# Transformer layer with self-attention, cross-attention and top-two routed expert feed-forward

A Trainium2 kernel in Tile, and a series of changes to it. Each change is traced through the code, then its result is given.

The kernel handles 32 sequences in eight groups of four and traces its work slot by slot: `put` and `put_late` list the calls of a slot, and one loop runs from the smallest slot to the largest. Each group is normalised, projected, attended over itself and over a context, then routed; its rows go by indirect DMA to `xslots`, from which the expert stage fetches blocks. Under `tc.manual_schedule(engines=IN_ORDER)` the PE, DVE and Activation queues keep the order of the code. Tiles share slots by tag: `xn`, `xr` and `xnT` have one, `pj` has two PSUM banks, `x` has five. A tile takes its slot at its first write and frees it when all its accessors are done, so a later tile that takes the same slot waits for the earlier tile's last reader.

## The inputs

The reference program's inputs, by name, type and shape:

~~~text
x: float32 [32, 112, 256]
ctx_1024: float32 [32, 375, 256]
L0_attn_W_qkv: float32 [256, 768]
L0_attn_W_out: float32 [256, 256]
L0_xattn_Wq: float32 [256, 256]
L0_xattn_Wkv: float32 [256, 512]
L0_xattn_Wo: float32 [256, 256]
L0_xattn_rel_bias: float32 [32, 16]
L0_ffn_router_w: float32 [8, 256]
L0_ffn_gate_w: float32 [8, 256, 512]
L0_ffn_gate_b: float32 [8, 512]
L0_ffn_up_w: float32 [8, 256, 512]
L0_ffn_up_b: float32 [8, 512]
L0_ffn_down_w: float32 [8, 512, 256]
L0_ffn_down_b: float32 [8, 256]
~~~

## The kernel

This version passes the check below. Parts that the changes do not touch are left out, as marked.

~~~python
from contextlib import ExitStack
from functools import partial
import numpy as np
import concourse.bass as bass
import concourse.tile as tile
from concourse import mybir
from concourse.masks import make_identity
from concourse._compat import with_exitstack
F32 = mybir.dt.float32
I32 = mybir.dt.int32
AF = mybir.ActivationFunctionType
ALU = mybir.AluOpType
AX = mybir.AxisListType
PSUM = bass.MemoryType.PSUM
DRAM = bass.MemoryType.DRAM
B, S, D = 32, 112, 256
H, DH = 16, 16
K = 375
WINDOW = 64
NBUCKET = 32
E, FF = 8, 512
P = 128
GB = 4
NG = B // GB
GT = GB * S
KC = 125
NKC = K // KC
NC2 = D // P
NFC = FF // P
NREL = S + K - 1
MASKED = -1.0e30
FAR = 3.0e38
EPS = 1e-5
NX = 5
NWARM = 24
LAG = 4
CAP = B * S
EARLY = 6
NFIRST = 10
NPAIR = 14
NHALF = 15
NT = NPAIR + NHALF
NB = 2 * NPAIR + NHALF
TOK = B * S
ROW = D + 1 + E
NONE = E * CAP
IN_ORDER = {mybir.EngineType.PE, mybir.EngineType.DVE, mybir.EngineType.Activation}
FILLS = 28
WROW = NC2 * FF * 2 + NFC * D + 2 * NFC
def _bucket(rel):
    n = abs(rel)
    starts = (12, 16, 23, 32, 46, 64, 91)
    b = n if n < 8 else 8 + sum(n >= s for s in starts)
    return b + (16 if rel > 0 else 0)
def _one_hot_buckets():
    t = np.zeros((NBUCKET, NREL), np.float32)
    for j in range(NREL):
        t[_bucket(K - 1 - j), j] = 1.0
    return t
def _head_parity():
    odd = (np.arange(P) // DH) % 2
    return np.stack([1 - odd, odd], 1).astype(np.float32)
# ... lines 63 to 80 left out
):
    nc = tc.nc
    const = ctx.enter_context(tc.tile_pool(name="const", bufs=1))
    resid = ctx.enter_context(tc.tile_pool(name="resid", bufs=1))
    slots = ctx.enter_context(tc.tile_pool(name="slots", bufs=1, space=DRAM))
    xs = {}
    taken = resid.tile([P, E], F32, name="taken")
    xslots = slots.tile([NONE + 1, ROW], F32, name="xslots")
    def load_x(g):
        xs[g] = resid.tile([S, GB, D], F32, tag="x", name=f"x{g}", bufs=NX)
        nc.sync.dma_start(xs[g], x[g * GB:(g + 1) * GB].rearrange("b s d -> s b d"))
    load_x(0)
    ident = const.tile([P, P], F32, name="ident")
    make_identity(nc, ident)
    par = const.tile([P, 2], F32, name="par")
    nc.sync.dma_start(par, parity)
    loose = {}
    def pool_order():
        traced = nc.cur_bb.bb.instructions
        mark, before_these, these, group = traced[-1], [], [], None
        def queue():
# ... lines 102 to 106 left out
            for ins in traced[k:]:
# ... lines 108 to 113 left out
                for other in before_these:
                    tc.add_manual_dep(
# ... lines 116 to 122 left out
    keep = ctx.enter_context(tc.tile_pool(name="keep", bufs=1))
    small = ctx.enter_context(tc.tile_pool(name="small", bufs=3))
    dram = ctx.enter_context(tc.tile_pool(name="dram", bufs=1, space=DRAM))
    ps_sc = ctx.enter_context(tc.tile_pool(name="ps_sc", bufs=4, space=PSUM))
    ps_tr = ctx.enter_context(tc.tile_pool(name="ps_tr", bufs=2, space=PSUM))
    ps_pj = ctx.enter_context(tc.tile_pool(name="ps_pj", bufs=2, space=PSUM))
    def whole(name, shape, pattern, base=0, channel=0):
        i = keep.tile(shape, I32, tag="whole", name=f"{name}_i")
        nc.gpsimd.iota(i, pattern=pattern, base=base, channel_multiplier=channel)
        f = keep.tile(shape, F32, name=name)
        nc.gpsimd.tensor_copy(f, i)
        return f
    def over(v, shape, axis):
        return v.unsqueeze(axis).to_broadcast(shape)
    def row_of(ap):
        return bass.IndirectOffsetOnAxis(ap=ap, axis=0)
    with ExitStack() as att, ExitStack() as own_att:
        wpool = att.enter_context(tc.tile_pool(name="wpool", bufs=1))
        one = att.enter_context(tc.tile_pool(name="one", bufs=1))
        two = att.enter_context(tc.tile_pool(name="two", bufs=2))
        selfp = own_att.enter_context(tc.tile_pool(name="selfp", bufs=1, side="right"))
        def weight(name, ap, n, pool=wpool):
            t = pool.tile([P, NC2, n], F32, tag=name, name=name)
            nc.sync.dma_start(t, ap.rearrange("(c p) n -> p c n", p=P))
            return t
        w_qkv_sb = weight("w_qkv_sb", w_qkv, 3 * D, selfp)
        w_out_sb = weight("w_out_sb", w_out, D, selfp)
        hot = two.tile([NBUCKET, NREL], F32, tag="ct", name="hot")
        nc.sync.dma_start(hot, one_hot)
        rb = wpool.tile([NBUCKET, H], F32, name="rb")
# ... lines 153 to 156 left out
        rw_sb = keep.tile([P, NC2, 32], F32, name="rw_sb")
        db_sb = keep.tile([64, D], F32, name="db_sb")
        gates_sb = keep.tile([S, 2, 2, 32], F32, name="gates_sb")
# ... lines 160 to 166 left out
        neghalf = keep.tile([S, GB], F32, name="neghalf")
        nc.gpsimd.memset(neghalf, -0.5)
        normed = {}
        def first_norm():
            xg = xs[0]
            st = small.tile([S, GB, nc.vector.BN_STATS_DIM], F32, tag="st", name="st_first")
            mv = small.tile([S, GB, nc.vector.BN_AGGR_DIM], F32, tag="mv", name="mv_first")
            rstd = small.tile([S, GB], F32, tag="rstd", name="rstd_first")
            shift = small.tile([S, GB], F32, tag="shift", name="shift_first")
            xn = selfp.tile([S, GB, D], F32, tag="xn", name="xn_first")
# ... lines 177 to 200 left out
        warm = ps_pj.tile([P, P], F32, tag="pj", name="warm")
# ... lines 202 to 204 left out
        wmask = selfp.tile([S, S], F32, name="wmask")
# ... lines 206 to 214 left out
        before = keep.tile([S, E, E], F32, name="before")
# ... lines 216 to 220 left out
        earlier = keep.tile([S, S], F32, name="earlier")
# ... lines 222 to 226 left out
        ones = keep.tile([S, P], F32, name="ones")
# ... lines 228 to 230 left out
        zeros = wpool.tile([P, ROW], F32, name="zeros")
# ... lines 232 to 236 left out
        bias = wpool.tile([S, H, K], F32, name="bias")
        def spread_bias():
            vps = ps_pj.tile([P, 512], F32, tag="pj", name="vps")
            nc.tensor.matmul(vps[:H, :NREL], rb, hot, start=True, stop=True)
            by_rel = two.tile([H, NREL], F32, tag="ct", name="by_rel")
            nc.vector.tensor_copy(by_rel, vps[:H, :NREL])
            by_rel_d = dram.tile([H, NREL], F32, name="by_rel_d")
# ... lines 244 to 252 left out
        def follow(ins, others, reason):
            for other in others:
                tc.add_manual_dep(
                    ins, other.name,
                    mybir.DependencyInfo(mybir.DependencyClass.Sync, mybir.DependencyReason.DATA),
                    reason=reason,
                )
        def padded(name, rows, n, pool=wpool):
            t = pool.tile([rows, n, H, 2 * DH], F32, name=name)
            nc.gpsimd.memset(t, 0.0)
            nc.gpsimd.memset(t[:, :, :, DH:DH + 1], 1.0)
            return t
        v_self = padded("v_self", S, GB, selfp)
        outs = [one.tile([P, 2, 2, NC2, P], F32, name=f"outs{i}") for i in range(2)]
        for t in outs:
            nc.gpsimd.memset(t[:, :, :, :, S:], 1.0)
        v_cross = [padded(f"v_cross{i}", KC, NKC) for i in range(2)]
        self_in, cross_q, keys, turned, avs = {}, {}, {}, {}, {}
        def norm(g, n, b2):
            xg = xs[g]
            if b2 == 0:
                normed[g, n] = (
                    small.tile([S, GB, nc.vector.BN_STATS_DIM], F32, tag="st", name=f"st{g}_{n}"),
                    small.tile([S, GB, nc.vector.BN_AGGR_DIM], F32, tag="mv", name=f"mv{g}_{n}"),
                )
            st, mv = normed[g, n]
            for b in (2 * b2, 2 * b2 + 1):
                nc.vector.bn_stats(out=st[:, b, :], in_=xg[:, b, :])
                nc.vector.bn_aggr(out=mv[:, b, :], in_=st[:, b, :])
            if b2 == 0:
                return
            rstd = small.tile([S, GB], F32, tag="rstd", name=f"rstd{g}_{n}")
            shift = small.tile([S, GB], F32, tag="shift", name=f"shift{g}_{n}")
            nc.gpsimd.tensor_scalar(rstd, mv[:, :, 1], EPS, None, op0=ALU.add)
            nc.gpsimd.tensor_tensor(rstd, rstd, neghalf, op=ALU.pow)
            nc.gpsimd.tensor_tensor(shift, mv[:, :, 0], rstd, op=ALU.mult)
            nc.gpsimd.tensor_scalar(shift, shift, -1.0, None, op0=ALU.mult)
            normed[g, n] = rstd, shift
        def scale(g, n, b2):
            if b2 == 0:
                tag, width = ("xr", ROW) if n == 3 else ("xn", D)
                pool = keep if n == 3 else selfp
                xn = pool.tile([S, GB, width], F32, tag=tag, name=f"xn{g}_{n}")
                normed[g, n] = xn, *normed[g, n]
            xn, rstd, shift = normed[g, n]
            for b in (2 * b2, 2 * b2 + 1):
                nc.scalar.activation(
                    xn[:, b, :D], xs[g][:, b, :], AF.Identity,
                    bias=shift[:, b:b + 1], scale=rstd[:, b:b + 1],
                )
            if b2 == 1:
                normed[g, n] = [xn]
        def norm_t(g, n, c):
            if c == 0:
                normed[g, n].append(keep.tile([P, NC2, GT], F32, tag="xnT", name=f"xnT{g}_{n}"))
            xn, xnT = normed[g, n]
            tp = ps_pj.tile([P, GB, S], F32, tag="pj", name=f"tp{g}_{n}_{c}")
            for b in range(GB):
                nc.tensor.transpose(tp[:, b, :], xn[:, b, c * P:(c + 1) * P], ident[:S, :S])
            nc.scalar.copy(xnT[:, c, :], tp.rearrange("p b s -> p (b s)"))
        def project(ps, w, xT):
            for k in range(NC2):
                nc.tensor.matmul(ps, w[:, k, :], xT[:, k, :], start=(k == 0), stop=(k == NC2 - 1))
        def by_parity(dst, ps, at_once=False):
            nc.scalar.mul(dst[:, 0, :], ps, par[:, 0:1])
            if at_once:
                nc.vector.tensor_scalar(dst[:, 1, :], ps, par[:, 1:2], None, op0=ALU.mult)
            else:
                nc.scalar.mul(dst[:, 1, :], ps, par[:, 1:2])
        def self_q(g, c):
            q = selfp.tile([P, GT], F32, tag=f"q_self{c}", name=f"q_self{g}_{c}")
            ps = ps_pj.tile([P, GT], F32, tag="pj", name=f"qps{g}_{c}")
            project(ps, w_qkv_sb[:, :, c * P:(c + 1) * P], normed[g, 1][1])
            nc.scalar.mul(q, ps, DH ** -0.5)
            self_in[g, c] = [q]
        def self_k(g, c):
            k = selfp.tile([P, 2, GT], F32, tag=f"k_self{c}", name=f"k_self{g}_{c}")
            ps = ps_pj.tile([P, GT], F32, tag="pj", name=f"kps{g}_{c}")
            project(ps, w_qkv_sb[:, :, D + c * P:D + (c + 1) * P], normed[g, 1][1])
            by_parity(k, ps, g == 0)
            self_in[g, c].append(k)
        def heads(v):
            return v.rearrange("q (h d) -> q h d", d=DH)
        def self_v(g, b2):
            xnT = normed[g, 1][1]
            ps = ps_pj.tile([S, 2, D], F32, tag="pj", name=f"vps{g}_{b2}")
            for i in range(2):
                b = 2 * b2 + i
                for k in range(NC2):
                    nc.tensor.matmul(
# ... lines 343 to 345 left out
            nc.scalar.copy(
                v_self[:, 2 * b2:2 * b2 + 2, :, 0:DH],
                ps.rearrange("q i (h d) -> q i h d", d=DH),
            )
        def cross_queries(g, c):
            if c == 0:
                cross_q[g] = two.tile([P, NC2, 2, GT], F32, tag="q_cross", name=f"q_cross{g}")
            ps = ps_pj.tile([P, GT], F32, tag="pj", name=f"q2ps{g}_{c}")
            project(ps, wq_sb[:, :, c * P:(c + 1) * P], normed[g, 2][1])
            by_parity(cross_q[g][:, c], ps, g == 0)
        def load_context(g, b):
            ct = two.tile([P, NC2, K], F32, tag="ct", name=f"ct{g}_{b}")
            nc.sync.dma_start(ct, ctx_t[g * GB + b].rearrange("(c p) k -> p c k", p=P))
            keys[g, b] = [ct]
        def cross_k(g, b, c):
            if c == 0:
                keys[g, b].append(two.tile([P, NC2, K], F32, tag="kT", name=f"kT{g}_{b}"))
            ct, kT = keys[g, b]
            ps = ps_pj.tile([P, K], F32, tag="pj", name=f"k2ps{g}_{b}_{c}")
            project(ps, wkv_sb[:, :, c * P:(c + 1) * P], ct)
            nc.scalar.copy(kT[:, c, :], ps)
        def cross_v(g, b, js):
            ct = keys[g, b][0]
            ps = ps_pj.tile([KC, len(js), D], F32, tag="pj", name=f"v2ps{g}_{b}_{js[0]}")
# ... lines 370 to 379 left out
        def scores(cross, selfs):
            name = "_".join(str(v) for part in (cross or (), *selfs) for v in part)
            w = two.tile([S, 4, K + S], F32, tag="w", name=f"w{name}", bufs=3)
            low = small.tile([S, 3, 4], F32, tag="low", name=f"low{name}")
            at = K if cross else 0
            sc = [ps_sc.tile([S, 512], F32, tag="sc", name=f"sc{name}_{r}") for r in range(4)]
# ... lines 386 to 428 left out
        def weigh(cross, selfs, j, w):
            n = NKC if cross else 0
            if j == 0:
                name = "_".join(str(v) for part in (cross or (), *selfs) for v in part)
                wT = two.tile([KC, NKC + 1, 4, S], F32, tag="wT", name=f"wT{name}", bufs=3)
# ... lines 434 to 440 left out
            tp = ps_tr.tile([KC, 4, S], F32, tag="tr", name=f"{kind}tr{wT.name}_{j}")
# ... lines 442 to 444 left out
        def average(half, cross, own):
            sides = [("c", cross)] * bool(cross) + [("s", own)] * bool(own)
            av = ps_pj.tile(
# ... lines 448 to 470 left out
        def divide(cross, own):
            out_t, n = avs[cross, own], bool(cross) + bool(own)
            by_q = one.tile([P, 2, 2, 8, 2 * DH], F32, tag="by_q", name=f"by_q{len(queries)}")
# ... lines 474 to 478 left out
            tot = small.tile([P, 32], F32, tag="tot_av", name=f"tot_av{len(queries)}")
# ... lines 480 to 485 left out
        def turn(cross, own):
            out_t, by_q, n = avs[cross, own], queries[cross, own], bool(cross) + bool(own)
            for i in range(n):
                nc.vector.transpose(
                    out_t[:, i, 0].rearrange("q c k -> q (c k)"),
                    by_q[:, i, :, :, 0:DH].rearrange("q p m d -> q m p d"),
                )
        def attended(cross, own):
# ... lines 494 to 496 left out
            ps = ps_pj.tile([S, len(sides), D], F32, tag="pj", name=f"ops{name}")
# ... lines 498 to 508 left out
        def logits(g):
            xnT = normed[g, 3][1]
            ps = ps_pj.tile([P, S], F32, tag="pj", name=f"lgps{g}")
            for k in range(NC2):
                for b in range(GB):
                    nc.tensor.matmul(
                        ps[32 * b:32 * b + 32, :], rw_sb[:, k, :], xnT[:, k, b * S:(b + 1) * S],
                        start=(k == 0), stop=(k == NC2 - 1),
                    )
            lT = small.tile([P, S], F32, tag="lT", name=f"lT{g}", bufs=1)
            nc.scalar.copy(lT, ps)
            probs[g] = lT
        def choose(g):
            ps = ps_pj.tile([S, GB, 32], F32, tag="pj", name=f"lg{g}")
            nc.tensor.transpose(ps.rearrange("s b e -> s (b e)"), probs[g], ident)
            lg = ps[:, :, :E]
            top = small.tile([S, GB], F32, tag="top", name=f"top{g}")
            pr = small.tile([S, GB, E], F32, tag="pr", name=f"pr{g}")
            nc.vector.tensor_reduce(top, lg, AX.X, ALU.max)
            nc.vector.tensor_tensor(
                pr, lg, top.unsqueeze(2).to_broadcast([S, GB, E]), op=ALU.subtract
            )
            nc.scalar.activation(pr, pr, AF.Exp)
            probs[g] = [pr]
        def rank(g):
            pr = probs[g][0]
            tot = small.tile([S, GB], F32, tag="tot", name=f"tot{g}")
            nc.vector.tensor_reduce(tot, pr, AX.X, ALU.add)
            nc.vector.reciprocal(tot, tot)
            nc.gpsimd.tensor_tensor(
                pr, pr, tot.unsqueeze(2).to_broadcast([S, GB, E]), op=ALU.mult
            )
            mine = pr.unsqueeze(3).to_broadcast(four)
            other = pr.unsqueeze(2).to_broadcast(four)
            gt = small.tile(four, F32, tag="gt", name=f"gt{g}", bufs=1)
            eq = small.tile(four, F32, tag="eq", name=f"eq{g}", bufs=1)
# ... lines 545 to 547 left out
        def front(g):
            pr, gt, eq = probs[g]
            nc.gpsimd.tensor_tensor(
                eq, eq, before.unsqueeze(1).to_broadcast(four), op=ALU.mult
            )
            nc.gpsimd.tensor_tensor(gt, gt, eq, op=ALU.add)
        def gate(g):
            pr, gt, _ = probs.pop(g)
            rank = small.tile([S, GB, E], F32, tag="rank", name=f"rank{g}")
            nc.vector.tensor_reduce(rank, gt, AX.X, ALU.add)
            picks = small.tile([S, 2, GB, E], F32, tag="picks", name=f"picks{g}")
            nc.gpsimd.tensor_scalar(picks[:, 0], rank, 0.5, None, op0=ALU.is_lt)
            nc.gpsimd.tensor_scalar(picks[:, 1], rank, 1.5, None, op0=ALU.is_lt)
            nc.gpsimd.tensor_tensor(pr, pr, picks[:, 1], op=ALU.mult)
            picked[g] = picks
            gates_of[g] = pr
        def weight_gates(g):
            pr = gates_of[g]
            tot2 = small.tile([S, GB], F32, tag="tot", name=f"tot2{g}")
            nc.vector.tensor_reduce(tot2, pr, AX.X, ALU.add)
            nc.gpsimd.tensor_scalar(tot2, tot2, 1e-9, None, op0=ALU.add)
            nc.vector.reciprocal(tot2, tot2)
            xn = normed[g, 3][0]
            gates = xn[:, :, D + 1:]
            nc.gpsimd.tensor_tensor(
                gates, pr, tot2.unsqueeze(2).to_broadcast([S, GB, E]), op=ALU.mult
            )
            nc.gpsimd.tensor_copy(
                gates_sb[:, :, :, :E].rearrange("s i b e -> s b i e"),
                gates.rearrange("s (b i) e -> s b i e", i=2),
            )
            nc.gpsimd.tensor_copy(xn[:, :, D], number[:, g * GB:(g + 1) * GB])
            gates_of.pop(g)
        rows_of = {}
        def count(g):
            count = ps_pj.tile([P, 2, GB * E], F32, tag="pj", name=f"count{g}")
            picks = picked[g][:, 1].rearrange("s b e -> s (b e)")
            nc.tensor.matmul(count[:S, 0, :], earlier, picks, start=True, stop=True)
            nc.tensor.matmul(count[:, 1, :], ones, picks, start=True, stop=True)
            row = small.tile([S, GB, E], F32, tag="row", name=f"row{g}")
            for b in range(GB):
                cols = slice(b * E, (b + 1) * E)
                nc.vector.tensor_tensor(
                    row[:, b, :], count[:S, 0, cols], taken[:S], op=ALU.add
                )
                nc.vector.tensor_tensor(taken, taken, count[:, 1, cols], op=ALU.add)
            rows_of[g] = row
        def address(g):
            row, picks = rows_of[g], picked.pop(g)
            part = small.tile([S, 2, GB, E], F32, tag="part", name=f"part{g}")
            at = small.tile([S, 2, GB], F32, tag="at", name=f"at{g}")
            for k in range(2):
                nc.gpsimd.tensor_tensor(part[:, k], row, picks[:, k], op=ALU.mult)
            nc.gpsimd.tensor_tensor(part[:, 1], part[:, 1], part[:, 0], op=ALU.subtract)
            nc.vector.tensor_reduce(at, part, AX.X, ALU.add)
            to = small.tile([S, 2, GB], I32, tag="to", name=f"to{g}")
            nc.vector.tensor_copy(to, at)
            rows_of[g] = to
        def send(g, b):
            to, xn = rows_of[g], normed[g, 3][0]
            for k in range(2):
                sent = nc.gpsimd.indirect_dma_start(
                    out=xslots, out_offset=bass.IndirectOffsetOnAxis(
                        ap=to[:, k, b:b + 1], axis=0),
                    in_=xn[:, b, :], in_offset=None,
                )
                tc.declare_no_dep(sent.ins, group="sent", reason="rows differ")
                tc.add_to_no_dep_group("sent", sent.ins)
                all_sent.append(sent.ins)
                loose[sent.ins.name] = "sent"
        def blank(i, after):
            n = NONE // FILLS
            part = xslots[i * n:(i + 1) * n, :].rearrange("(p n) d -> p n d", p=P)
            filled = nc.sync.dma_start(part, zeros.unsqueeze(1).to_broadcast([P, n // P, ROW]))
            follow(filled.ins, [scored[after]], "not sooner")
        turned_gates = {}
        def turn_gates(g):
            tp = ps_pj.tile([64, 2, S], F32, tag="pj", name=f"gtp{g}")
            for i in range(2):
                nc.tensor.transpose(
                    tp[:, i, :], gates_sb[:, i].rearrange("s b e -> s (b e)"), ident[:S, :S]
                )
            gT = small.tile([64, 2, S], F32, tag="gT", name=f"gT{g}", bufs=1)
            nc.scalar.copy(gT, tp)
            turned_gates[g] = gT
        def down_bias(g):
            gT = turned_gates.pop(g)
            ps = [ps_pj.tile([S, 2, D], F32, tag="pj", name=f"dbps{g}_{b2}") for b2 in range(2)]
# ... lines 636 to 651 left out
        index = [whole("index_p", [P, NPAIR], [[1, NPAIR]])]
        index.append(whole("index_h", [P, NHALF], [[1, NHALF]]))
        slot_at = keep.tile([P, NB], F32, name="slot_at")
        beyond = keep.tile([P, NB], F32, name="beyond")
        for at_blocks, n, m in ((pairs, NPAIR, 2), (singles, NHALF, 1)):
            for t, step, base in ((slot_at, m * P, 0), (beyond, 0, TOK)):
                i = keep.tile([P, n, m], I32, tag="whole", name=f"of{m}_{base}_i")
                nc.gpsimd.iota(
                    i, pattern=[[step, n], [P, m]], base=base, channel_multiplier=1
                )
                nc.gpsimd.tensor_copy(
                    t[:, at_blocks], i.rearrange("p n m -> p (n m)")
                )
        upto = keep.tile([P, E, E], F32, name="upto")
        nc.gpsimd.memset(upto, 1.0)
        nc.gpsimd.affine_select(
            out=upto, in_=upto, compare_op=ALU.is_ge, fill=0.0,
            base=0, pattern=[[1, E], [-1, E]], channel_multiplier=0,
        )
        plans = {}
        def tmp(name, shape, tag=None, **kw):
            return keep.tile(shape, F32, tag=tag or name, name=f"{name}{len(plans)}", **kw)
        def marks(v, edges_, op, name):
            n = edges_.shape[-1]
            fills = tmp(f"fills_{name}", [P, E, n], "large")
            out_ = tmp(name, [P, E], bufs=2)
            nc.vector.tensor_tensor(fills, over(v, [P, E, n], 2), edges_, op=op)
            nc.vector.tensor_reduce(out_, fills, AX.X, ALU.add)
            return out_
        def lay_out(which, npair, nhalf, start, have, pairs_of, blocks_of):
            kinds = [(0, npair, slice(0, npair), 2)]
            if nhalf:
                kinds.append((1, nhalf, slice(npair, npair + nhalf), 1))
            nt = npair + nhalf
            ends, begins = tmp("ends", [P, 2, E]), tmp("begins", [P, 2, E])
            paired, left = tmp("paired", [P, E], bufs=2), tmp("left", [P, E])
            def in_order(k, counts):
                sums = tmp("sums", [P, E, E])
                nc.vector.tensor_tensor(sums, over(counts, [P, E, E], 1), upto, op=ALU.mult)
                nc.vector.tensor_reduce(ends[:, k], sums, AX.X, ALU.add)
                nc.vector.tensor_tensor(begins[:, k], ends[:, k], counts, op=ALU.subtract)
# ... lines 693 to 729 left out
            weigh_i = keep.tile([P, nt], I32, tag="weigh", name=f"weigh{which}", bufs=2)
# ... lines 731 to 759 left out
            rows_i = keep.tile([P, nb], I32, tag="rows_i", name=f"rows_i{which}", bufs=2)
# ... lines 761 to 767 left out
            plans[which] = weigh_i, rows_i, aside, own, paired
        def first_plan():
            have = tmp("have", [P, E], bufs=2)
            nc.vector.tensor_tensor(have, taken, region, op=ALU.subtract)
            full = marks(have, edges[:, :, 2::2], ALU.is_ge, "pairs_of")
            yield
            yield from lay_out(0, NFIRST, 0, region, have, full, None)
        def later_plan():
            done = plans[0][4]
            start, have = tmp("start", [P, E]), tmp("have", [P, E], bufs=2)
            nc.vector.scalar_tensor_tensor(
                start, done, float(2 * P), region, op0=ALU.mult, op1=ALU.add
            )
            nc.vector.tensor_tensor(have, taken, start, op=ALU.subtract)
            blocks_of = marks(have, edges, ALU.is_gt, "blocks_of")
            pairs_of = marks(blocks_of, evens, ALU.is_ge, "pairs_of")
            yield
            yield from lay_out(1, NPAIR, NHALF, start, have, pairs_of, blocks_of)
        order = [(0, i, 2 * i, 2) for i in range(NFIRST)]
        halves = 0
        for i in range(NPAIR):
            order.append((1, i, 2 * i, 2))
            while halves * NPAIR < (i + 1) * NHALF:
                order.append((1, NPAIR + halves, 2 * NPAIR + halves, 1))
                halves += 1
        pool_of, fetched = {}, {}
        def fetch_weights(k):
            which, i, first, n = order[k]
            weigh_i = plans[which][0]
            early = k < 2
            w = pool_of["early" if early else "wts"].tile(
                [P, WROW], F32, tag="w", name=f"w{k}", bufs=2 if early else 5
            )
            nc.gpsimd.indirect_dma_start(
                out=w, out_offset=None, in_=expert_w, in_offset=row_of(weigh_i[:, i:i + 1])
            )
            fetched[k] = [w]
        def fetch_rows(k):
            which, i, first, n = order[k]
            rows_i = plans[which][1]
            early = k < 2
            xg = pool_of["early" if early else "work"].tile(
                [P, 2, ROW], F32, tag="xg", name=f"xg{k}", bufs=2 if early else 5
            )
            for h in range(n):
                got = nc.gpsimd.indirect_dma_start(
                    out=xg[:, h, :], out_offset=None, in_=xslots,
                    in_offset=row_of(rows_i[:, first + h:first + h + 1]),
                )
                follow(got.ins, all_sent[:2 * B * EARLY // NG] if which == 0 else all_sent, "rows")
            fetched[k].append(xg)
        def fetch(k):
            fetch_weights(k)
            fetch_rows(k)
        def target(k):
            which, i, first, n = order[k]
            aside, own = plans[which][2:4]
            xg, work = fetched[k][1], pool_of["work"]
            to = work.tile([P, 2], I32, tag="to", name=f"to{k}")
            gates = work.tile([P, 2, E], F32, tag="gates", name=f"gates{k}")
            gate = work.tile([P, 2], F32, tag="gate", name=f"gate{k}")
            nc.vector.tensor_tensor(
                to[:, :n], xg[:, :n, D], aside[:, first:first + n], op=ALU.add
            )
            nc.vector.tensor_tensor(
                gates[:, :n], xg[:, :n, D + 1:], over(own[:, i], [P, n, E], 1), op=ALU.mult
            )
            nc.vector.tensor_reduce(gate[:, :n], gates[:, :n], AX.X, ALU.add)
            return to, gate
        def tiles_of(k):
            return pool_of["work" if k else "early"]
        def once(k, n=1):
            return {} if k else {"bufs": n}
        def hidden_of(k):
            return tiles_of(k).tile([P, NFC, 2 * P], F32, tag="hid", name=f"hid{k}", **once(k))
        def turned_in(k):
            n, xg = order[k][3], fetched[k][1]
            tp = ps_tr.tile([P, NC2, 2 * P], F32, tag="tr", name=f"xtp{k}")
            for c in range(NC2):
                for h in range(n):
                    nc.tensor.transpose(
                        tp[:, c, h * P:(h + 1) * P], xg[:, h, c * P:(c + 1) * P], ident
                    )
            xT = tiles_of(k).tile([P, NC2, 2 * P], F32, tag="xT", name=f"xT{k}", **once(k))
            nc.vector.tensor_copy(xT[:, :, :n * P], tp[:, :, :n * P])
            return xT
        def hidden(k, xT, hid, f):
            st, w = order[k][3] * P, fetched[k][0]
            bias_at = 2 * NC2 * FF + NFC * D
            ps = ps_sc.tile([P, 2, 2 * P], F32, tag="sc", name=f"gu{k}_{f}")
# ... lines 858 to 864 left out
            sil = tiles_of(k).tile([P, 2 * P], F32, tag="sil", name=f"sil{k}_{f}", **once(k, 2))
# ... lines 866 to 872 left out
        def down(k, hid, to, gate):
            n, w = order[k][3], fetched.pop(k)[0]
            py = ps_pj.tile([P, 2, D], F32, tag="pj", name=f"py{k}")
# ... lines 876 to 882 left out
            y = pool_of["work"].tile([P, 2, D], F32, tag="y", name=f"y{k}")
# ... lines 884 to 894 left out
        def begin():
            begun.extend((turned_in(0), hidden_of(0)))
        def go_on(f):
            hidden(0, *begun, f)
        def experts():
            fetch(2)
            pending = None
            for k in range(len(order)):
                if k + 3 < len(order):
                    fetch(k + 3)
                if k:
                    hid = hidden_of(k)
                    for f in range(NFC):
                        hidden(k, xT, hid, f)
                        if f == 1:
                            yield
                else:
                    hid = begun[1]
                    yield
                to, gate = target(k)
                yield
                if k + 1 < len(order):
                    xT = turned_in(k + 1)
                if pending is not None:
                    down(*pending)
                pending = (k, hid, to, gate)
                if k == len(order) - 2:
                    down(*pending)
                    pending = None
            down(*pending)
        steps, averages, items = {}, {}, {}
        def put(slot, fn, *args):
            steps.setdefault(slot, []).append(partial(fn, *args))
        late = {}
        def put_late(slot, fn, *args):
            late.setdefault(slot, []).append(partial(fn, *args))
        def put_norm(norm_at, norm_t_at, g, n, scale_at=None):
            for c in range(NC2):
                put_late(norm_at - 2 + c, norm, g, n, c)
                put(scale_at or norm_at + 1, scale, g, n, c)
                put(norm_t_at, norm_t, g, n, c)
        def put_self_inputs(g, norm_at, norm_t_at, at, v_at, scale_at=None):
            put_norm(norm_at, norm_t_at, g, 1, scale_at)
            for c in range(NC2):
                put(at[c], self_q, g, c)
                put(at[c], self_k, g, c)
                put(v_at[c], self_v, g, c)
        def put_queries(g, norm_at, norm_t_at, q_at):
            put_norm(norm_at, norm_t_at, g, 2)
            for c in range(NC2):
                put(q_at + c, cross_queries, g, c)
        def put_route(g, norm_at, norm_t_at):
            put_norm(norm_at, norm_t_at, g, 3)
            put(norm_t_at + 1, logits, g)
            for i, fn in enumerate((choose, rank, front, gate, weight_gates, count, address)):
                put_late(norm_t_at + 1 + i, fn, g)
            for b in range(GB):
                put(norm_t_at + 8 + b, send, g, b)
            put(norm_t_at + 7, turn_gates, g)
            put(norm_t_at + 9, down_bias, g)
        lead = 20
        slot_of = {}
        def place(slot, kind, *parts):
            cross, selfs = items.get(slot, (None, []))
            if kind == "c":
                cross = parts[0]
            else:
                selfs = list(parts)
            items[slot] = cross, selfs
            for part in parts:
                slot_of[kind, *part] = slot
        base = {g: lead + g * 4 * GB for g in range(NG + 1)}
        for b in range(GB):
            for c in range(NC2):
                for g, first in ((0, 0), (1, 9)):
                    place(first + 2 * b + c, "s", (g, b, 2 * c), (g, b, 2 * c + 1))
            for s in range(4):
                for g in range(NG):
                    place(base[g] + 4 * b + s, "c", (g, b, s))
                for g in range(2, NG):
                    place(base[g - 2] + LAG + 4 * b + s, "s", (g, b, s))
        for half in range(2):
            for kind in "cs":
# ... lines 978 to 981 left out
        for (slot, half), sides in averages.items():
            if half == 1:
                both = sides.get("c"), sides.get("s")
                put_late(slot, divide, *both)
                put_late(slot + 1, turn, *both)
                put_late(slot + 2, attended, *both)
        for i in range(FILLS):
            after = divmod(i // 4, GB) + (i % 4,)
            put(slot_of["c", *after], blank, i, after)
        batches = [(g, b) for g in range(NG) for b in range(GB)]
        for i, gb in enumerate(batches):
            prior = [slot_of["c", *batches[i - 1], s] for s in range(4)] if i else [15, 16, 17, 18]
            put(slot_of["c", *batches[i - 2], 1] if i > 1 else 0, load_context, *gb)
            put(prior[1], cross_k, *gb, 0)
            put(prior[2], cross_k, *gb, 1)
            put(prior[3], cross_v, *gb, (0, 1))
            put(slot_of["c", *gb, 0], cross_v, *gb, (2,))
        for c in range(NC2):
            put(-2, norm_t, 0, 1, c)
            for fn in (self_q, self_k):
                put(c - 1, fn, 0, c)
        for c in range(NC2):
            put(c, self_v, 0, c)
        put(-1, spread_bias)
        put_self_inputs(1, 1, 5, (7, 8), (10, 11))
        put_queries(0, 13, 17, 18)
        for g in range(NG):
            if g:
                put_route(g - 1, base[g] + 6, base[g] + 9)
            if g + 1 < NG:
                put_queries(g + 1, base[g] + 10, base[g] + 13, base[g] + 14)
            if g + 2 < NG:
                put_self_inputs(
                    g + 2, base[g] - 2 if g else 9, base[g] + 1, (base[g] + 2, base[g] + LAG),
                    (base[g] + 6, base[g] + 7), base[g] - 1,
                )
            if g >= NX:
                put(base[g - NX + 1] + 22, load_x, g)
        put_route(NG - 1, base[NG] + 5, base[NG] + 8)
        free_self, free_all = base[NG - 1], base[NG] + 5
        plan_at = {base[EARLY + 1] - 1: first_plan, base[NG] + 14: later_plan}
        for k in range(2):
            put(base[EARLY + 1] + 5 + 2 * k, fetch_weights, k)
            put(base[EARLY + 1] + 6 + 2 * k, fetch_rows, k)
        put(base[NG] + 1, begin)
        put(base[NG] + 2, go_on, 0)
        steps[base[NG] + 3].insert(0, partial(go_on, 1))
        put(base[NG] + 3, go_on, 2)
        put_late(base[NG] + 4, go_on, 3)
        made = {}
        with tc.manual_schedule(engines=IN_ORDER):
            queue_pool = pool_order()
            def do(part):
                part()
                queue_pool()
            planning, tiles = iter(()), iter(())
            for slot in range(min(steps), max(steps) + 1):
                if slot == free_self:
                    own_att.close()
                    pool_of["early"] = ctx.enter_context(
                        tc.tile_pool(name="early", side="right", reuse_waits="tile")
                    )
                if slot == free_all:
                    att.close()
                    for name, bufs in (("wts", 5), ("work", 3)):
                        pool_of[name] = ctx.enter_context(
                            tc.tile_pool(name=name, bufs=bufs, reuse_waits="tile")
# ... lines 1049 to 1084 left out
def kernel(**inputs):
# ... lines 1086 to 1088 left out
    def rows(w):
        n = w.shape[-1]
        return w.reshape(E, -1, P, n).transpose(0, 2, 1, 3).reshape(E * P, -1)
# ... lines 1092 to 1112 left out
    for name, v in feeds:
        v = np.ascontiguousarray(v)
        arrays[f"in_{name}_dram"] = v
        args.append(
            nc.dram_tensor(
# ... lines 1118 to 1120 left out
    args.append(nc.dram_tensor("out_0_dram", (TOK + 2 * P, D), F32, kind="ExternalOutput").ap())
# ... lines 1122 to 1126 left out
~~~

## The check

Each version is built for the chip and then run in the instruction-level simulator with its race detector on. The run must end, and the outputs must be finite and agree with the reference within bounds. A version can fail by a data race (a PSUM bank conflict among them), a semaphore race, a deadlock, NaN or inf, wrong values, a read of memory that it has not written, or a refusal by the build. The simulator fills memory that was never written with NaN and refuses most reads of bytes that still belong to an earlier tile. Tile gives a tile its slot at its first write; tiles of one tag take their slots in the order in which the code first writes them, while other ready work may be reordered; a deadlock over slots is found when the kernel is built.

## Change 1, to the kernel above

~~~diff
--- before.py
+++ after.py
@@ -352,7 +352,7 @@
                 cross_q[g] = two.tile([P, NC2, 2, GT], F32, tag="q_cross", name=f"q_cross{g}")
             ps = ps_pj.tile([P, GT], F32, tag="pj", name=f"q2ps{g}_{c}")
             project(ps, wq_sb[:, :, c * P:(c + 1) * P], normed[g, 2][1])
-            by_parity(cross_q[g][:, c], ps, g == 0)
+            by_parity(cross_q[g][:, c], ps)
         def load_context(g, b):
             ct = two.tile([P, NC2, K], F32, tag="ct", name=f"ct{g}_{b}")
             nc.sync.dma_start(ct, ctx_t[g * GB + b].rearrange("(c p) k -> p c k", p=P))
~~~

For group 0, `cross_queries` no longer passes the `at_once` flag, so the odd-parity half of `cross_q` is written by `nc.scalar.mul` instead of `nc.vector.tensor_scalar`. Two things are to be checked: whether the in-order Activation queue can run the added write without waiting on work queued behind it, and whether each `pj` slot holding `ps` stays unreused until both parity writes have read it.

`put_queries(0, 13, 17, 18)` runs `cross_queries(0, c)` at slots 18 and 19. `by_parity` issues `nc.scalar.mul(dst[:, 0, :], ps, par[:, 0:1])` and, directly behind it on the same queue, `nc.scalar.mul(dst[:, 1, :], ps, par[:, 1:2])`. The second reads the same `ps`, completed by the same two matmuls of `project`, and the constant `par`. Its destination is the other half of chunk `c` in a `q_cross` tile whose slot is already taken by the first write. Whatever lets the first write start also serves the second, and nothing queued later on Activation feeds either.

`ps_pj` has `bufs=2`. The release of a `pj` tile depends on every accessor, so the bank of `ps` passes on only after both multiplications have read it. The later matmul that takes the bank waits for them, while they wait for the matmuls of `ps`, for `par` and for work traced ahead of them, so no circle forms.

`par` holds 0 and 1, so the fp32 products are the same on either engine, and groups from 1 on already took this branch.

Verdict: it passes the check.

Result: the version passed the check.

## Change 2, to the kernel above

~~~diff
--- before.py
+++ after.py
@@ -1003,7 +1003,7 @@
         for c in range(NC2):
             put(c, self_v, 0, c)
         put(-1, spread_bias)
-        put_self_inputs(1, 1, 5, (7, 8), (10, 11))
+        put_self_inputs(1, 0, 5, (7, 8), (10, 11))
         put_queries(0, 13, 17, 18)
         for g in range(NG):
             if g:
~~~

The `norm_at` argument of group 1's `put_self_inputs` goes from 1 to 0, so both `norm` halves and both `scale` calls are placed one slot earlier. Two things are to be checked: whether the slot loop visits slot -2, with `xs[1]` already present, so that `norm(1, 1, 0)` is issued, and whether `norm_t` of group 0 has read `xn_first` before `scale` rewrites the single `xn` slot.

`put(-2, norm_t, 0, 1, c)` makes -2 a key of `steps`, and the loop runs over `range(min(steps), max(steps) + 1)`, so slot -2 is visited. With `norm_at` 0, `put_late(norm_at - 2 + c, norm, g, n, c)` lists the two halves at slots -2 and -1 in place of -1 and 0. The slotted loads under `if g >= NX:` are those of groups 5 to 7, and tag `x` has five buffers, so group 1's tile waits for no other group. The projections `self_q(0, 0)` and `self_k(0, 0)` of slot -1, now passed over, fill `self_in` and not `xs`. `norm(1, 1, 0)` indexes the same tile as before, and its `bn_stats` waits for that tile's load.

The transposes that read `xn_first` are issued in slot -2. `scale(1, 1, c)` stands at `norm_at + 1`, slot 1, and its first write takes the single `xn` slot only when those transposes have finished. They need nothing from slot 1. `rstd` and `shift` are issued at late slot -1, ahead of `scale`, and `norm_t(1, 1)` follows at slot 5.

Verdict: it passes the check.

Result: the version passed the check.

## Change 3, on top of change 2

~~~diff
--- before.py
+++ after.py
@@ -1000,11 +1000,10 @@
             put(-2, norm_t, 0, 1, c)
             for fn in (self_q, self_k):
                 put(c - 1, fn, 0, c)
-        for c in range(NC2):
             put(c, self_v, 0, c)
         put(-1, spread_bias)
         put_self_inputs(1, 0, 5, (7, 8), (10, 11))
-        put_queries(0, 13, 17, 18)
+        put_queries(0, 14, 17, 18)
         for g in range(NG):
             if g:
                 put_route(g - 1, base[g] + 6, base[g] + 9)
~~~

`self_v` for group 0 is now put inside the preceding loop, ahead of the second `self_q` and `self_k`, and group 0's cross-query norm moves one slot later. Two things are to be checked: whether slot 0's new order still gives each call its `xnT` and a free `pj` slot, and whether `scale(0, 2)` fills `xn` before its `norm_t` and clear of group 2's use.

`norm_t(0, 1, 0)` and `norm_t(0, 1, 1)` both stand in slot -2 and write the two chunks of one `xnT`. Slot 0 now traces `self_v(0, 0)`, then `self_q(0, 1)` and `self_k(0, 1)`, where the version it starts from had `self_v` last. All three read that `xnT`, and none reads what another of them writes. Each call fills its own `pj` tile by matmul and empties it in the same call, by `nc.scalar.copy`, `nc.scalar.mul` or `by_parity`. With `bufs=2` a third tile waits for the first one's evacuation, which stands earlier on its in-order queue, so any order of the three can proceed.

`put_queries(0, 14, 17, 18)` lists `norm(0, 2, c)` at late slots 12 and 13, `scale` at 15 and `norm_t` at 17. `rstd` and `shift` therefore precede `scale`, and `scale` precedes the transposes.

On the single `xn` slot, group 1's `norm_t` is at 5, before 15, and `scale(2, 1)` is at `base[0] - 1`, slot 19, after 17. Each tile's readers come before the next tile's first write.

Verdict: it passes the check.

Result: the version passed the check.

## Change 4, to the kernel above

~~~diff
--- before.py
+++ after.py
@@ -553,19 +553,22 @@
             nc.gpsimd.tensor_tensor(gt, gt, eq, op=ALU.add)
         def gate(g):
             pr, gt, _ = probs.pop(g)
-            rank = small.tile([S, GB, E], F32, tag="rank", name=f"rank{g}")
+            rank = small.tile([S, GB, E], F32, tag="rank", name=f"rank{g}", bufs=1)
             nc.vector.tensor_reduce(rank, gt, AX.X, ALU.add)
-            picks = small.tile([S, 2, GB, E], F32, tag="picks", name=f"picks{g}")
+            picks = small.tile([S, 2, GB, E], F32, tag="picks", name=f"picks{g}", bufs=1)
             nc.gpsimd.tensor_scalar(picks[:, 0], rank, 0.5, None, op0=ALU.is_lt)
             nc.gpsimd.tensor_scalar(picks[:, 1], rank, 1.5, None, op0=ALU.is_lt)
             nc.gpsimd.tensor_tensor(pr, pr, picks[:, 1], op=ALU.mult)
             picked[g] = picks
             gates_of[g] = pr
-        def weight_gates(g):
+        def total(g):
             pr = gates_of[g]
             tot2 = small.tile([S, GB], F32, tag="tot", name=f"tot2{g}")
             nc.vector.tensor_reduce(tot2, pr, AX.X, ALU.add)
             nc.gpsimd.tensor_scalar(tot2, tot2, 1e-9, None, op0=ALU.add)
+            gates_of[g] = pr, tot2
+        def spread_gates(g):
+            pr, tot2 = gates_of.pop(g)
             nc.vector.reciprocal(tot2, tot2)
             xn = normed[g, 3][0]
             gates = xn[:, :, D + 1:]
@@ -577,7 +580,9 @@
                 gates.rearrange("s (b i) e -> s b i e", i=2),
             )
             nc.gpsimd.tensor_copy(xn[:, :, D], number[:, g * GB:(g + 1) * GB])
-            gates_of.pop(g)
+        def weight_gates(g):
+            total(g)
+            spread_gates(g)
         rows_of = {}
         def count(g):
             count = ps_pj.tile([P, 2, GB * E], F32, tag="pj", name=f"count{g}")
~~~

The `rank` and `picks` tiles drop to one buffer each, and `weight_gates` is split into `total` and `spread_gates`, which it calls in turn. Two things are to be checked: whether `count` and `address` of one group finish reading `picks` before `gate` of the next group writes that slot, and whether `gates_of[g]` carries `pr` and `tot2` intact from `total` to `spread_gates`.

`put_route` lists `gate` at late slot `norm_t_at + 4`, `count` at `+ 6` and `address` at `+ 7`. Group g has `norm_t_at` equal to `base[g + 1] + 9`, and group 7 has `base[NG] + 8`, so neighbouring groups lie 16 slots apart, the last pair 15. From `address` of one group to `gate` of the next there are 13 slots, at the end 12. The readers of `picks` are the product in `gate`, the two matmuls in `count` and the products in `address`. The next `gate` waits for all of them on the one slot, and none of them needs anything from that `gate`. `rank` is written by one DVE reduction and read by two Pool comparisons inside `gate`, so its slot is free long before the next group.

`gate` stores `gates_of[g] = pr`. `total` reads it, reduces into `tot2`, adds 1e-9 and stores `pr, tot2`; `spread_gates` pops that pair and starts with `nc.vector.reciprocal(tot2, tot2)`. `weight_gates` calls the two back to back, so the instructions and their order equal the old body's, and the pop has moved to the front.

Verdict: it passes the check.

Result: the version passed the check.

## Change 5, to the kernel above

~~~diff
--- before.py
+++ after.py
@@ -592,20 +592,26 @@
                 )
                 nc.vector.tensor_tensor(taken, taken, count[:, 1, cols], op=ALU.add)
             rows_of[g] = row
-        def address(g):
+        def address_parts(g):
             row, picks = rows_of[g], picked.pop(g)
-            part = small.tile([S, 2, GB, E], F32, tag="part", name=f"part{g}")
+            part = small.tile([S, 2, GB, E], F32, tag="part", name=f"part{g}", bufs=1)
             at = small.tile([S, 2, GB], F32, tag="at", name=f"at{g}")
             for k in range(2):
                 nc.gpsimd.tensor_tensor(part[:, k], row, picks[:, k], op=ALU.mult)
             nc.gpsimd.tensor_tensor(part[:, 1], part[:, 1], part[:, 0], op=ALU.subtract)
+            rows_of[g] = at, part
+        def whole_address(g):
+            at, part = rows_of[g]
             nc.vector.tensor_reduce(at, part, AX.X, ALU.add)
             to = small.tile([S, 2, GB], I32, tag="to", name=f"to{g}")
             nc.vector.tensor_copy(to, at)
             rows_of[g] = to
-        def send(g, b):
+        def address(g):
+            address_parts(g)
+            whole_address(g)
+        def send(g, b, ks=(0, 1)):
             to, xn = rows_of[g], normed[g, 3][0]
-            for k in range(2):
+            for k in ks:
                 sent = nc.gpsimd.indirect_dma_start(
                     out=xslots, out_offset=bass.IndirectOffsetOnAxis(
                         ap=to[:, k, b:b + 1], axis=0),
@@ -669,6 +675,7 @@
             base=0, pattern=[[1, E], [-1, E]], channel_multiplier=0,
         )
         plans = {}
+        in_tail = keep.tile([1, 1], I32, name="in_tail")
         def tmp(name, shape, tag=None, **kw):
             return keep.tile(shape, F32, tag=tag or name, name=f"{name}{len(plans)}", **kw)
         def marks(v, edges_, op, name):
~~~

`address` is split into `address_parts` and `whole_address`, `part` drops to one buffer, `send` gains a `ks` argument, and a tile `in_tail` is requested from `keep` but not used. Two things are to be checked: whether the build accepts `in_tail`, a tile with no write and no read, and whether `part` of one group is fully reduced into `at` before the next group's products overwrite its slot.

`in_tail = keep.tile([1, 1], I32, name="in_tail")` is a request with a tag of its own. A tile gets its slot at its first write, and this one has none. It holds nothing that another tag could wait for, and with no read there are no unwritten bytes to meet. The build has no instruction to order for it.

`part` is written by three Pool instructions in `address_parts`: two products and the subtraction. `whole_address`, called next by `address`, reads it with `nc.vector.tensor_reduce(at, part, AX.X, ALU.add)`, its last use. `address` runs at late slot `norm_t_at + 7`, so the next group's products are traced 16 slots later, 15 for the last pair. They wait for that reduction on the single slot, and the reduction needs this group's `part`, a slot of `at` and DVE work traced before those products, so no circle arises.

`rows_of[g]` goes from `row` to `(at, part)` to `to` inside one `address` call. `send` stands at `norm_t_at + 8 + b` and finds `to`. Its default `ks=(0, 1)` walks the same two indices as `range(2)`.

Verdict: it passes the check.

Result: the version passed the check.

## Change 6, on top of change 2

~~~diff
--- before.py
+++ after.py
@@ -928,13 +928,15 @@
         late = {}
         def put_late(slot, fn, *args):
             late.setdefault(slot, []).append(partial(fn, *args))
-        def put_norm(norm_at, norm_t_at, g, n, scale_at=None):
+        def put_norm(norm_at, norm_t_at, g, n):
             for c in range(NC2):
                 put_late(norm_at - 2 + c, norm, g, n, c)
-                put(scale_at or norm_at + 1, scale, g, n, c)
+            for c in range(NC2):
+                put(norm_at + 1, scale, g, n, c)
+            for c in range(NC2):
                 put(norm_t_at, norm_t, g, n, c)
-        def put_self_inputs(g, norm_at, norm_t_at, at, v_at, scale_at=None):
-            put_norm(norm_at, norm_t_at, g, 1, scale_at)
+        def put_self_inputs(g, norm_at, norm_t_at, at, v_at):
+            put_norm(norm_at, norm_t_at, g, 1)
             for c in range(NC2):
                 put(at[c], self_q, g, c)
                 put(at[c], self_k, g, c)
@@ -1013,7 +1015,7 @@
             if g + 2 < NG:
                 put_self_inputs(
                     g + 2, base[g] - 2 if g else 9, base[g] + 1, (base[g] + 2, base[g] + LAG),
-                    (base[g] + 6, base[g] + 7), base[g] - 1,
+                    (base[g] + 6, base[g] + 7),
                 )
             if g >= NX:
                 put(base[g - NX + 1] + 22, load_x, g)
~~~

The `scale_at` argument is removed, so every `scale` is put at `norm_at + 1`, which for group 2's self inputs means slot 10 instead of 19. Two things are to be checked: whether the uses of the single `xn` slot by `scale` and `norm_t` for groups 2 and 0 follow one another without a circular wait, and whether `scale(2, 1)` finds `rstd` and `shift` already issued by `norm`.

`selfp` has `bufs=1`, so tag `xn` has one slot. `put_self_inputs(2, 9, 21, ...)` now puts `scale(2, 1, c)` at slot 10, while its `norm_t` stays at 21. `put_queries(0, 13, 17, 18)` puts `scale(0, 2, c)` at 14 and its `norm_t` at 17. Group 1's `norm_t` at slot 5 frees the slot, and at slot 10 `xn2_1` takes it.

At slot 14 the Activation queue reaches the first write of `xn0_2` and must wait until `xn2_1` is released. That needs the eight transposes of `norm_t(2, 1)`, which PE holds at slot 21. PE runs in code order, and ahead of them at slot 17 stand the transposes of `norm_t(0, 2)`. Those read `xn0_2`, which the blocked activation has yet to write. Activation waits for PE and PE for Activation, with the one slot held: a circle that the build finds.

The second place is in order: `norm(2, 1, 1)` at late slot 8 stores `rstd, shift` before slot 10. The deadlock at `xn` remains, and work queued behind it never gets its slots.

Verdict: it deadlocks.

Result: the version deadlocked.

~~~text
DeadlockException: Deadlock detected!
Tile x5_4402 (needed by I-4403, InstDMACopy from kernel.py::91) is waiting for a slot of tag 'x' of pool 'resid' (bufs=5); all of that tag's slots are held by x0_65, x1_126, x2_128, x3_130, x4_132.
Tile ct0_2_1286 (needed by I-1287, InstDMACopy from kernel.py::358) is waiting for a slot of tag 'ct' of pool 'two' (bufs=2); all of that tag's slots are held by ct0_0_341, ct0_1_343.
Tile xn0_2_1028 (needed by I-1029, InstActivation from kernel.py::299) is waiting for a slot of tag 'xn' of pool 'selfp' (bufs=1); all of that tag's slots are held by xn2_1_820.
If the tiles on a line above must be live at the same time, raise bufs= for their tag or give some of them another tag.
  line 1124, in kernel: with tile.TileContext(nc) as tc:
~~~
